# A change to a kernel

A Trainium2 kernel in Tile for eight cores. Each change is traced through the code before it is run; then its result is given, and at the end why.

## The inputs

From the reference program:

~~~python
kernel_name = 'mk_flamingo_gated_d1_seqx_r4_573a83'
~~~

The reference program's inputs, by name, type and shape, before any split over the cores:

~~~text
x: bfloat16 [16, 128, 256]
ctx_1024: bfloat16 [16, 128, 256]
g_xattn: bfloat16 [1]
g_ffn: bfloat16 [1]
L0_xattn_Wq: bfloat16 [256, 256]
L0_xattn_bq: bfloat16 [256]
L0_xattn_Wk: bfloat16 [256, 256]
L0_xattn_bk: bfloat16 [256]
L0_xattn_Wv: bfloat16 [256, 256]
L0_xattn_bv: bfloat16 [256]
L0_xattn_Wo: bfloat16 [256, 256]
L0_xattn_bo: bfloat16 [256]
L0_ffn_Wg: bfloat16 [256, 16]
L0_ffn_W1: bfloat16 [16, 256, 512]
L0_ffn_b1: bfloat16 [16, 512]
L0_ffn_W11: bfloat16 [16, 256, 512]
L0_ffn_b11: bfloat16 [16, 512]
L0_ffn_W2: bfloat16 [16, 512, 256]
L0_ffn_b2: bfloat16 [16, 256]
L0_ffn_Ws1: bfloat16 [256, 1024]
L0_ffn_bs1: bfloat16 [1024]
L0_ffn_Ws11: bfloat16 [256, 1024]
L0_ffn_bs11: bfloat16 [1024]
L0_ffn_Ws2: bfloat16 [1024, 256]
L0_ffn_bs2: bfloat16 [256]
~~~

## The kernel

This version passes the check below.

~~~python
import numpy as np
import concourse.bass as bass
import concourse.tile as tile
from concourse import mybir
from concourse.libnrt import (
    TRN2_NUM_CORES_PER_NODE as NODE,
    PhysicalAddress,
    get_dma_mask_from_physical,
    logical_to_physical_core_id,
)
from concourse.kernels.custom_comms.operand import DstId, remote_transfer
F32 = mybir.dt.float32
BF = mybir.dt.bfloat16
U16 = mybir.dt.uint16
U32 = mybir.dt.uint32
I32 = mybir.dt.int32
ALU = mybir.AluOpType
ACT = mybir.ActivationFunctionType
AX = mybir.AxisListType
C = 56
CAP = 56
NE = 16
G4 = 4
def input_shard_spec():
    a = ("core_a", "core_b", "hbm")
    return {"x": (a, None, None), "ctx_1024": (a, None, None)}
def _bf16_bits(a):
    return (np.ascontiguousarray(a, dtype=np.float32).view(np.uint32) >> 16).astype(np.uint16)
def kernel(tc, ins, outs):
    nc = tc.nc
    with tc.sbuf_pool(name="w", bufs=1) as wp, tc.sbuf_pool(name="s", bufs=1) as sp, \
            tc.psum_pool(name="ps", bufs=1) as pp:
        rx = [sp.tile([128, G4, 2, 2, C], BF, name=f"rx{i}") for i in range(2)]
        yr = [sp.tile([2 * C, 4, 256], BF, name=f"yr{i}") for i in range(2)]
        every = [sp.tile([128, 8, 256], BF, name=f"every{i}") for i in range(2)]
        with tc.collective(replica_groups=[list(range(8))], shared_outs=[t[:] for t in rx + yr + every], sems=8) as cc:
            with tc.manual_schedule():
                _body(tc, nc, ins, outs, wp, sp, pp, cc, rx, yr, every)
def _body(tc, nc, ins, outs, wp, sp, pp, cc, rx, yr, every):
    V, A, P, T, SP = nc.vector, nc.scalar, nc.gpsimd, nc.tensor, nc.sync
    out = outs[0]
    p = np.arange(128)
    cb_np = np.concatenate([(p[:, None] < p[None, :]), np.ones((128, 128)),
                            np.broadcast_to(np.arange(1, 129), (128, 128)), p[:, None]], 1)
    cf_np = np.concatenate([(p[:, None] // 16 % 4 == np.arange(8)[None, :]), np.broadcast_to(np.arange(16), (128, 16)),
                            np.broadcast_to(np.arange(1, 129), (128, 128))], 1).astype(np.float32)
    NB = cb_np.shape[1]
    cb_d = nc.inline_tensor(_bf16_bits(cb_np), name="cb16")
    cf_d = nc.inline_tensor(np.ascontiguousarray(cf_np), name="cf32")
    def st(shape, dt, name, bufs=None):
        if bufs:
            return sp.tile(shape, dt, name=name, tag=name, bufs=bufs)
        return sp.tile(shape, dt, name=name)
    def gen(dt=F32, tag="g", bufs=6):
        return pp.tile([128, 512] if dt == F32 else [128, 1024], dt, name=tag, tag=tag, bufs=bufs)
    def on_arms(f):
        for arm in tc.SwitchCoreId([mybir.EngineType.Pool], n=2 * NODE):
            phys_of = [logical_to_physical_core_id(lg, arm.node_id_4 & 1, trn_type="TRN2") for lg in range(NODE)]
            base = arm.logical % NODE
            base -= base % 8
            f(arm.logical % 8, phys_of[base:base + 8])
    def pick(ps, pd, n, taken):
        free = get_dma_mask_from_physical(ps, pd) & ~taken
        mine = [e for e in range(16) if free >> e & 1][:n]
        assert len(mine) == n
        return sum(1 << e for e in mine)
    def xfer(pd, mask, sem, src, dst):
        pa = PhysicalAddress.from_phys(pd)
        return remote_transfer(dst_ids=[DstId(rid=pa.rid, pnc=pa.pnc)], dma_engine_mask=mask, remote_sem=sem.sem, src=src, dst=dst)
    x = st([128, 2, 256], BF, "x")
    cx = st([128, 2, 256], BF, "cx")
    wraw = [st([128, 2, 256], BF, f"wraw{i}") for i in range(4)]
    cbu = st([128, NB], U16, "cb")
    idt = st([128, 128], BF, "idt")
    cf = st([128, 152], F32, "cf")
    cb, idb = cbu[:].bitcast(BF), idt[:]
    browa = st([128, 128], BF, "browa")
    browb = st([128, 128], BF, "browb")
    vpad = st([128, 256], BF, "vpad")
    gx = st([128, 2], BF, "gx")
    wg = st([128, 2, 16], BF, "wg")
    b2p = st([128, 256], BF, "b2p")
    b1p = st([128, 2, 512], BF, "b1p")
    qM = st([128, 2, 2, 256], BF, "qM")
    ws1 = wp.tile([128, 2, 1024], BF, name="ws1")
    ws11 = wp.tile([128, 2, 1024], BF, name="ws11")
    ws2 = wp.tile([128, 8, 256], BF, name="ws2")
    w1 = wp.tile([128, 4, 2, 512], BF, name="w1")
    w11 = wp.tile([128, 4, 2, 512], BF, name="w11")
    w2 = wp.tile([128, 4, 4, 256], BF, name="w2")
    wz = st([128, 128], BF, "wz")
    nhalf = st([128, 2], F32, "nhalf")
    G = st([128, 2, 128], BF, "G")
    msk = st([128, 2, 128], BF, "msk")
    va = st([128, 2, 16, 17], BF, "va")
    def wload(eng, i, n):
        eng.dma_start(out=wraw[i][:], in_=ins["L0_xattn_" + n][:, :].rearrange("(k p) d -> p k d", p=128))
    def rows(eng, dst, name):
        eng.dma_start(out=dst, in_=ins["L0_" + name][:].rearrange("(t p) -> t p", p=128))
    dmy = st([128, 1], F32, "dmy")
    V.memset(idt[:], 0.0)
    V.memset(wz[:], 0.0)
    P.affine_select(out=idb, in_=idb, compare_op=ALU.not_equal, fill=1.0, base=0, pattern=[[-1, 128]], channel_multiplier=1)
    V.memset(nhalf[:], -0.5)
    A.activation(dmy[:], nhalf[:, 0:1], ACT.Exp)
    V.memset(browa[:], 0.0)
    SP.dma_start(out=x[:], in_=ins["x"][:, :, :].rearrange("b t d -> t b d"))
    A.dma_start(out=cx[:], in_=ins["ctx_1024"][:, :, :].rearrange("b t d -> t b d"))
    wload(SP, 0, "Wk")
    wload(SP, 1, "Wq")
    rows(P, browa[2:4, :], "xattn_bk")
    rows(P, browa[0:2, :], "xattn_bq")
    SP.dma_start(out=cf[:, 0:24], in_=cf_d[:, 0:24])
    wload(SP, 2, "Wv")
    for t_ in (browb, vpad, b2p, G, msk):
        V.memset(t_[:], 0.0)
    V.memset(G[:, :, 16:17], 1.0)
    V.memset(va[:, :, :, 16:17], 1.0)
    V.memset(qM[:], 0.0)
    wload(SP, 3, "Wo")
    SP.dma_start(out=cbu[:], in_=cb_d[:, :])
    SP.dma_start(out=cf[:, 24:152], in_=cf_d[:, 24:152])
    SP.dma_start(out=gx[:, 0:1], in_=ins["g_xattn"][:].unsqueeze(0).to_broadcast([128, 1]))
    SP.dma_start(out=gx[:, 1:2], in_=ins["g_ffn"][:].unsqueeze(0).to_broadcast([128, 1]))
    SP.dma_start(out=wg[:], in_=ins["L0_ffn_Wg"][:, :].rearrange("(k p) e -> p k e", p=128))
    rows(SP, browb[0:8, :], "ffn_bs1")
    rows(SP, browb[8:16, :], "ffn_bs11")
    rows(SP, browb[48:50, :], "xattn_bv")
    rows(SP, browb[50:52, :], "xattn_bo")
    SP.dma_start(out=vpad[0:1, :], in_=ins["L0_xattn_bo"][:].unsqueeze(0))
    pid = SP.partition_id()
    e0 = (pid % G4) * 4
    for i, n in enumerate(["b1", "b11"]):
        SP.dma_start(out=browb[16 + 16 * i:32 + 16 * i, :], in_=ins["L0_ffn_" + n][bass.ds(e0, 4), :].rearrange("e (t p) -> (e t) p", p=128))
    SP.dma_start(out=ws1[:], in_=ins["L0_ffn_Ws1"][:, :].rearrange("(k p) h -> p k h", p=128))
    SP.dma_start(out=ws11[:], in_=ins["L0_ffn_Ws11"][:, :].rearrange("(k p) h -> p k h", p=128))
    SP.dma_start(out=ws2[:], in_=ins["L0_ffn_Ws2"][:, :].rearrange("(t p) d -> p t d", p=128))
    SP.dma_start(out=w1[:], in_=ins["L0_ffn_W1"][bass.ds(e0, 4)].rearrange("e (k p) h -> p e k h", p=128))
    SP.dma_start(out=w11[:], in_=ins["L0_ffn_W11"][bass.ds(e0, 4)].rearrange("e (k p) h -> p e k h", p=128))
    SP.dma_start(out=w2[:], in_=ins["L0_ffn_W2"][bass.ds(e0, 4)].rearrange("e (t p) d -> p e t d", p=128))
    SP.dma_start(out=b2p[0:16, :], in_=ins["L0_ffn_b2"][:, :])
    SP.dma_start(out=b2p[16:17, :], in_=ins["L0_ffn_bs2"][:].unsqueeze(0))
    tri_, ones_, iotac, ecol = (cb[:, 0:128], cb[:, 128:256], cb[:, 256:384], cb[:, 384:385])
    hmf, iota16, iotaf = cf[:, 0:8], cf[:, 8:24], cf[:, 24:152]
    wps = gen()
    def warm(n):
        for _ in range(n):
            T.matmul(wps[:].rearrange("p (r t) -> p r t", r=4), lhsT=wz[:], rhs=wz[:].unsqueeze(1).to_broadcast([128, 4, 128]), start=True, stop=True)
    warm(6)
    xn = st([128, 2, 256], BF, "xn")
    mva, rsa = st([128, 2, 2], F32, "mva"), st([128, 2], F32, "rsa")
    s6s = [st([128, 6], F32, f"s6{b}") for b in range(2)]
    for b in range(2):
        V.bn_stats(s6s[b][:], x[:, b, :])
    for b in range(2):
        V.bn_aggr(mva[:, b], s6s[b][:])
    V.tensor_scalar(rsa[:], mva[:, :, 1], 1e-5, None, op0=ALU.add)
    P.tensor_tensor(rsa[:], rsa[:], nhalf[:], op=ALU.pow)
    P.memset(b1p[:], 0.0)
    SP.dma_start(out=b1p[0:16, 0, :], in_=ins["L0_ffn_b1"][:, :])
    SP.dma_start(out=b1p[0:16, 1, :], in_=ins["L0_ffn_b11"][:, :])
    def tr4(src, dst, evac):
        t = gen(BF)
        for k in range(2):
            for o in range(2):
                T.transpose(t[:, k * 256 + o * 128:k * 256 + o * 128 + 128], src[:, o, k * 128:k * 128 + 128], idb)
        evac(dst[:], t[:, 0:512].rearrange("p (k t) -> p k t", k=2))
    wT = [st([128, 2, 256], BF, f"wT{i}") for i in range(4)]
    cT = st([128, 2, 256], BF, "cT")
    xT = st([128, 2, 256], BF, "xT")
    kT = st([128, 2, 256], BF, "kT")
    kM = st([128, 2, 4, 256], BF, "kM")
    bca = st([128, 4], F32, "bca")
    bvc = st([128, 2], BF, "bvc")
    def proj(wi, rhs, o):
        t = gen()
        for k in range(2):
            T.matmul(t[:, 0:256], lhsT=wT[wi][:, k, o * 128:o * 128 + 128], rhs=rhs[:, k, :], start=k == 0, stop=k == 1)
        return t
    tr4(wraw[0], wT[0], V.tensor_copy)
    tr4(cx, cT, A.copy)
    tr4(wraw[1], wT[1], A.copy)
    t = gen(BF)
    T.transpose(t[:, 0:128], browa[:], idb)
    for b in range(2):
        V.tensor_scalar(xn[:, b, :], x[:, b, :], mva[:, b, 0:1], rsa[:, b:b + 1], op0=ALU.subtract, op1=ALU.mult)
    V.tensor_copy(bca[:], t[:, 0:4])
    tk = [proj(0, cT, 0)]
    tr4(xn, xT, V.tensor_copy)
    tk.append(proj(0, cT, 1))
    warm(1)
    tq = [proj(1, xT, o) for o in range(2)]
    def k_out(o):
        A.activation(kT[:, o, :], tk[o][:, 0:256], ACT.Identity, bias=bca[:, 2 + o:3 + o])
    def q_out(o, f):
        h = slice(64 * f, 64 * f + 64)
        A.activation(qM[h, o, f, :], tq[o][h, 0:256], ACT.Identity, bias=bca[h, o:o + 1])
    k_out(0)
    q_out(0, 0)
    q_out(0, 1)
    k_out(1)
    def kmask(o, lo, hi):
        for h in range(4):
            V.tensor_scalar(kM[:, o, h, lo:hi], kT[:, o, lo:hi], hmf[:, h:h + 1], None, op0=ALU.mult)
    kmask(0, 0, 128)
    kmask(0, 128, 256)
    def vproj():
        tr4(wraw[2], wT[2], A.copy)
    def vproj2():
        t = gen()
        for b in range(2):
            for k in range(2):
                T.matmul(t[:, b * 256:b * 256 + 256], lhsT=cT[:, k, b * 128:b * 128 + 128], rhs=wT[2][:, k, :], start=k == 0, stop=k == 1)
        A.copy(va[:, :, :, 0:16], t[:].rearrange("p (b h d) -> p b h d", b=2, h=16))
    x1 = st([128, 2, 256], F32, "x1")
    tg = st([128, 2], F32, "tg")
    nms, pTs, aos = {}, {}, {}
    def s_max(i):
        b, g = divmod(i, 4)
        s_ps = gen()
        T.matmul(s_ps[:].rearrange("p (h t) -> p h t", h=4), lhsT=qM[:, g // 2, g % 2, b * 128:b * 128 + 128],
                 rhs=kM[:, g // 2, :, b * 128:b * 128 + 128], start=True, stop=True)
        nm = st([128, 4], BF, "nm", 4)
        V.tensor_reduce(nm[:], s_ps[:].rearrange("p (h t) -> p h t", h=4), axis=AX.X, op=ALU.max, negate=True)
        nms[i] = nm
    def s_exp(i):
        b, g = divmod(i, 4)
        stp = gen()
        for h in range(4):
            T.matmul(stp[:, h * 128:h * 128 + 128], lhsT=kM[:, g // 2, h, b * 128:b * 128 + 128],
                     rhs=qM[:, g // 2, g % 2, b * 128:b * 128 + 128], start=h == 0, stop=False, skip_group_check=True)
        for h in range(4):
            T.matmul(stp[:, h * 128:h * 128 + 128], lhsT=nms[i][:, h:h + 1].to_broadcast([128, 128]), rhs=idb, start=False, stop=h == 3, skip_group_check=True)
        pT = st([128, 4, 128], BF, "pT", 4)
        A.activation(pT[:], stp[:].rearrange("p (h t) -> p h t", h=4), ACT.Exp, scale=0.25)
        pTs[i] = pT
    def av(i):
        b, g = divmod(i, 4)
        if g == 0:
            aos[b] = gen(tag="ao", bufs=2)
        for h in range(4):
            hh = 4 * g + h
            T.matmul(aos[b][:, hh * 17:hh * 17 + 17], lhsT=pTs[i][:, h, :], rhs=va[:, b, hh, :], start=True, stop=True)
    ats, atT, ops = {}, {}, {}
    def norm(b):
        rec = st([128, 16], F32, "rec", 2)
        aov = aos[b][:, 0:272].rearrange("p (h d) -> p h d", d=17)
        V.reciprocal(rec[:], aov[:, :, 16])
        at = st([128, 16, 16], BF, "at", 2)
        V.tensor_tensor(at[:], aov[:, :, 0:16], rec[:].unsqueeze(2).to_broadcast([128, 16, 16]), op=ALU.mult)
        ats[b] = at
    xpb, obias = st([128, 2, 256], F32, "xpb"), st([128, 256], F32, "obias")
    def x_bias():
        t = gen()
        T.matmul(t[:, 0:256], lhsT=ones_, rhs=vpad[:], start=True, stop=False)
        for k in range(2):
            T.matmul(t[:, 0:256], lhsT=bvc[:, k:k + 1].to_broadcast([128, 128]), rhs=wT[3][:, k, :], start=False, stop=k == 1)
        A.activation(obias[:], t[:, 0:256], ACT.Identity, scale=tg[:, 0:1])
        P.tensor_tensor(xpb[:], x[:], obias[:].unsqueeze(1).to_broadcast([128, 2, 256]), op=ALU.add)
    def norm_t(b):
        t = gen(BF)
        for k in range(2):
            T.transpose(t[:, k * 128:k * 128 + 128], ats[b][:, 8 * k:8 * k + 8, :].rearrange("p h d -> p (h d)"), idb)
        aT = st([128, 2, 128], BF, "aT", 2)
        A.copy(aT[:], t[:, 0:256].rearrange("p (k t) -> p k t", k=2))
        atT[b] = aT
    def wo(b):
        ops[b] = gen()
        for k in range(2):
            T.matmul(ops[b][:, 0:256], lhsT=atT[b][:, k, :], rhs=wT[3][:, k, :], start=k == 0, stop=k == 1)
    def x1_nat(b):
        V.scalar_tensor_tensor(x1[:, b, :], ops[b][:, 0:256], tg[:, 0:1], xpb[:, b, :], op0=ALU.mult, op1=ALU.add)
    xTr = st([128, 2, 2, 128], F32, "xTr")
    tgb = st([128, 2], F32, "tgb")
    def x_raw_t():
        t = gen()
        for m in range(2):
            for k in range(2):
                T.matmul(t[:, m:m + 1], lhsT=wT[3][:, k, m * 128:m * 128 + 128], rhs=bvc[:, k:k + 1], start=k == 0, stop=k == 1)
        V.tensor_tensor(tgb[:], t[:, 0:2], bcb[:, 50:52], op=ALU.add)
        V.tensor_scalar(tgb[:], tgb[:], tg[:, 0:1], None, op0=ALU.mult)
        t = gen(BF)
        for m in range(2):
            for b in range(2):
                T.transpose(t[:, m * 256 + b * 128:m * 256 + b * 128 + 128], x[:, b, m * 128:m * 128 + 128], idb)
        return t
    def x_raw_t2(t):
        for m in range(2):
            A.activation(xTr[:, :, m, :], t[:, m * 256:m * 256 + 256].rearrange("p (b t) -> p b t", b=2), ACT.Identity, bias=tgb[:, m:m + 1])
    opT = {}
    def woT(b):
        t = gen()
        for m in range(2):
            for k in range(2):
                T.matmul(t[:, m * 128:m * 128 + 128], lhsT=wT[3][:, k, m * 128:m * 128 + 128], rhs=atT[b][:, k, :], start=k == 0, stop=k == 1)
        opT[b] = t
    def x1_tr(b):
        V.scalar_tensor_tensor(xfT[:, b], opT[b][:, 0:256].rearrange("p (m t) -> p m t", m=2), tg[:, 0:1], xTr[:, b], op0=ALU.mult, op1=ALU.add)
    xb = st([128, 2, 256], BF, "xb")
    xfT = st([128, 2, 2, 128], F32, "xfT")
    xbT = st([128, 2, 2, 128], BF, "xbT")
    oo = st([128, 2, 2, 16], BF, "oo")
    pos1 = st([128, 2, 16], BF, "pos1")
    wgf = st([128, 2, 16], F32, "wgf")
    S = st([128, 2, 16, C], BF, "S")
    Sg = st([128, 2, 16, C], BF, "Sg")
    mvb, rsb = st([128, 2, 2], F32, "mvb"), st([128, 2], F32, "rsb")
    lgs = {}
    m8t = st([128, 2, 8], F32, "m8t")
    def center_wg():
        t = gen()
        for k in range(2):
            T.matmul(t[:, 0:16], lhsT=ones_, rhs=wg[:, k, :], start=k == 0, stop=k == 1)
        V.scalar_tensor_tensor(wgf[:], t[:, 0:16].unsqueeze(1).to_broadcast([128, 2, 16]), -1 / 256, wg[:], op0=ALU.mult, op1=ALU.add)
    s6b = {}
    def ln2_s(b):
        s6b[b] = st([128, 6], F32, "s6b", 2)
        V.bn_stats(s6b[b][:], x1[:, b, :])
    def ln2_g(b):
        V.bn_aggr(mvb[:, b], s6b[b][:])
    def ln2_a(b):
        V.tensor_scalar(rsb[:, b:b + 1], mvb[:, b, 1:2], 1e-5, None, op0=ALU.add)
        P.tensor_tensor(rsb[:, b:b + 1], rsb[:, b:b + 1], nhalf[:, 0:1], op=ALU.pow)
    def ln2_b(b):
        V.tensor_scalar(xb[:, b, :], x1[:, b, :], mvb[:, b, 0:1], rsb[:, b:b + 1], op0=ALU.subtract, op1=ALU.mult)
    def xb_t(b):
        t = gen(BF)
        for k in range(2):
            T.transpose(t[:, k * 128:k * 128 + 128], xb[:, b, k * 128:k * 128 + 128], idb)
        A.copy(xbT[:, b], t[:, 0:256].rearrange("p (k t) -> p k t", k=2))
    def logits(b):
        lg = gen()
        for k in range(2):
            T.matmul(lg[:, 0:16], lhsT=xfT[:, b, k, :], rhs=wgf[:, k, :], start=k == 0, stop=k == 1)
        lgs[b] = lg
    i8s = {}
    def topk(b):
        V.max(m8t[:, b], lgs[b][:, 0:16])
    def topk2(b):
        i8s[b] = st([128, 8], U32, "i8", 2)
        V.max_index(i8s[b][:], m8t[:, b], lgs[b][:, 0:16])
    def topk3(b):
        V.tensor_tensor(oo[:, b], i8s[b][:, 0:2].unsqueeze(2).to_broadcast([128, 2, 16]), iota16.unsqueeze(1).to_broadcast([128, 2, 16]), op=ALU.is_equal)
    def topk4(b):
        V.tensor_tensor(msk[:, b, 0:16], oo[:, b, 0], oo[:, b, 1], op=ALU.add)
    pps = {}
    def position(b):
        t = gen()
        for k in range(2 * b):
            T.matmul(t[:, 0:16], lhsT=ones_, rhs=oo[:, 0, k], start=k == 0, stop=False)
        for k in range(2):
            T.matmul(t[:, 0:16], lhsT=tri_, rhs=oo[:, b, k], start=b == 0 and k == 0, stop=k == 1)
        pps[b] = t
    def position2(b):
        V.scalar_tensor_tensor(pos1[:, b, :], pps[b][:, 0:16], 1.0, msk[:, b, 0:16], op0=ALU.add, op1=ALU.mult)
    def build_S(b, c):
        V.tensor_tensor(S[:, b].rearrange("p (d l) s -> p d l s", d=4)[:, :, 2 * c:2 * c + 2],
                        pos1[:, b, :].rearrange("p (d l) -> p d l", d=4)[:, :, 2 * c:2 * c + 2].unsqueeze(3).to_broadcast([128, 4, 2, C]),
                        iotac[:, 0:C].unsqueeze(1).unsqueeze(1).to_broadcast([128, 4, 2, C]), op=ALU.is_equal)
    gk = st([128, 2, 2], F32, "gk")
    gd, gth = st([128, 2], F32, "gd"), st([128, 2], F32, "gth")
    go, ga = st([128, 2, 16], F32, "go"), st([128, 2, 16], F32, "ga")
    def gates_a():
        V.tensor_tensor(gd[:], m8t[:, :, 0], m8t[:, :, 1], op=ALU.subtract)
    def gates_c():
        V.tensor_scalar(gk[:, :, 0], gth[:], 0.5, 0.5, op0=ALU.mult, op1=ALU.add)
        V.tensor_scalar(gk[:, :, 1], gth[:], -0.5, 0.5, op0=ALU.mult, op1=ALU.add)
        P.tensor_tensor(go[:], oo[:, :, 1], gk[:, :, 1:2].to_broadcast([128, 2, 16]), op=ALU.mult)
        P.tensor_tensor(ga[:], oo[:, :, 0], gk[:, :, 0:1].to_broadcast([128, 2, 16]), op=ALU.mult)
        P.tensor_tensor(G[:, :, 0:16], go[:], ga[:], op=ALU.add)
    def build_Sg(b):
        P.tensor_tensor(Sg[:, b], S[:, b], G[:, b, 0:16].unsqueeze(2).to_broadcast([128, 16, C]), op=ALU.mult)
    bcb = st([128, 52], F32, "bcb")
    hs = st([128, 2, 8, 128], BF, "hs")
    def ffn1(dst, W1, W11, rhs, n, b1, b11, eng=None):
        t = gen()
        for k in range(2):
            T.matmul(t[:, 0:n], lhsT=W1(k), rhs=rhs(k), start=k == 0, stop=k == 1)
        for k in range(2):
            T.matmul(t[:, n:2 * n], lhsT=W11(k), rhs=rhs(k), start=k == 0, stop=k == 1)
        s = st([128, 256], BF, "sil", 4)
        A.activation(s[:, 0:n], t[:, 0:n], ACT.Silu, bias=b1)
        if eng is P:
            u = st([128, 128], BF, "gat", 4)
            A.activation(u[:], t[:, n:2 * n], ACT.Identity, bias=b11)
            P.tensor_tensor(dst, u[:], s[:, 0:n], op=ALU.mult)
        else:
            V.scalar_tensor_tensor(dst, t[:, n:2 * n], b11, s[:, 0:n], op0=ALU.add, op1=ALU.mult)
    def shared1(b, h, eng=None):
        ffn1(hs[:, b, h, :], lambda k: ws1[:, k, h * 128:h * 128 + 128], lambda k: ws11[:, k, h * 128:h * 128 + 128],
             lambda k: xbT[:, b, k, :], 128, bcb[:, h:h + 1], bcb[:, 8 + h:9 + h], eng)
    acc = []
    nb, bse = st([128, 4], F32, "nb"), st([128, 2], F32, "bse")
    nbb = st([128, 1], BF, "nbb")
    ux, tot = st([128, 16], F32, "ux"), st([128, 1], I32, "tot")
    def shared2(b, lo=0, hi=8):
        for h in range(lo, hi):
            T.matmul(acc[b][:, 0:256], lhsT=hs[:, b, h, :], rhs=ws2[:, h, :], start=h == 0, stop=False)
    gT = [st([128, 4, 2, 2, C], BF, f"gT{c}") for c in range(2)]
    gps = {}
    def gather(b, c):
        for m in range(2):
            if b == 0:
                gps[c, m] = gen()
            T.matmul(gps[c, m][:, 0:8 * C].rearrange("p (d l s) -> p d l s", d=4, l=2), lhsT=xb[:, b, m * 128:m * 128 + 128], rhs=S[:, b].rearrange("p (d l) s -> p d l s", d=4)[:, :, 2 * c:2 * c + 2], start=b == 0, stop=b == 1)
            if b == 1:
                (V.tensor_copy if c and not m else A.copy)(gT[c][:, :, m], gps[c, m][:, 0:8 * C].rearrange("p (d l s) -> p d l s", d=4, l=2))
    def dispatch(r, phys):
        base = r - r % 4
        for c in range(2):
            taken, tr = 0, []
            for d in range(4):
                mask = pick(phys[r], phys[base + d], 4, taken)
                taken |= mask
                tr.append(xfer(phys[base + d], mask, cc.sems[7 * c], gT[c][:, d].rearrange("p m l s -> p (m l s)"), rx[c][:, r % 4].rearrange("p m l s -> p (m l s)")))
            cc.remote_dma_fused(tr)
    for i in range(10):
        if i < 8:
            s_max(i)
        if i == 0:
            vproj()
            q_out(1, 0)
        if i == 1:
            kmask(1, 0, 256)
        if 1 <= i <= 8:
            s_exp(i - 1)
        if i == 1:
            q_out(1, 1)
            vproj2()
        if i == 1:
            A.activation(tg[:], gx[:], ACT.Tanh)
        if i >= 2:
            av(i - 2)
        if i == 2:
            tr4(wraw[3], wT[3], A.copy)
        if i == 3:
            center_wg()
            t = gen(BF)
            T.transpose(t[:, 0:128], browb[:], idb)
            A.copy(bcb[:], t[:, 0:52])
            V.tensor_copy(bvc[:], bcb[:, 48:50])
        if i == 4:
            xrt = x_raw_t()
        if i == 5:
            x_raw_t2(xrt)
            norm(0)
            x_bias()
        if i == 6:
            norm_t(0)
        if i == 7:
            woT(0)
            x1_tr(0)
            wo(0)
            x1_nat(0)
            ln2_s(0)
        if i == 8:
            A.activation(dmy[:], nhalf[:, 0:1], ACT.Silu)
            logits(0)
    ln2_g(0)
    topk(0)
    ln2_a(0)
    topk2(0)
    norm(1)
    topk3(0)
    ln2_b(0)
    topk4(0)
    warm(3)
    norm_t(1)
    position(0)
    warm(1)
    position2(0)
    build_S(0, 0)
    acc += [gen(tag="ao", bufs=2) for _ in range(2)]
    woT(1)
    wo(1)
    x1_tr(1)
    xb_t(0)
    x1_nat(1)
    warm(2)
    logits(1)
    ln2_s(1)
    shared1(0, 0, P)
    topk(1)
    ln2_g(1)
    topk2(1)
    ln2_a(1)
    topk3(1)
    topk4(1)
    shared1(0, 1, P)
    build_S(0, 1)
    position(1)
    cnt = gen()
    for b in range(2):
        T.matmul(cnt[:, 0:1], lhsT=msk[:, b, :], rhs=ones_[:, 0:1], start=b == 0, stop=b == 1)
    for h in range(2, 6):
        shared1(0, h, P)
    position2(1)
    build_S(1, 0)
    ln2_b(1)
    build_S(1, 1)
    V.tensor_scalar(nb[:, 0:1], cnt[:, 0:1], -float(CAP), 0.0, op0=ALU.add, op1=ALU.max)
    gates_a()
    V.tensor_scalar(nb[:, 1:2], nb[:, 0:1], 1 / 32, 0.484375, op0=ALU.mult, op1=ALU.add)
    V.tensor_tensor(gd[:], gd[:], rsb[:], op=ALU.mult)
    V.tensor_scalar(nb[:, 2:3], nb[:, 1:2], 8388608.0, -8388608.0, op0=ALU.add, op1=ALU.add)
    V.tensor_copy(nbb[:], nb[:, 2:3])
    gather(0, 0)
    gather(1, 0)
    gather(0, 1)
    gather(1, 1)
    on_arms(dispatch)
    A.activation(gth[:], gd[:], ACT.Tanh, scale=0.5)
    bs = gen()
    T.matmul(bs[:, 0:16], lhsT=nbb[:].to_broadcast([128, 128]), rhs=tri_[:, 0:16], start=True, stop=True)
    T.matmul(bs[:, 16:17], lhsT=tri_, rhs=nbb[:], start=True, stop=True)
    T.matmul(bs[:, 17:18], lhsT=ones_, rhs=nbb[:], start=True, stop=True)
    for c in range(2):
        cc.wait_inc(cc.sems[7 * c], 16, acquire=[rx[c][:]])
    xb_t(1)
    for h in range(6, 8):
        shared1(0, h)
    shared2(0, 0, 6)
    xs = st([128, 2, 16], F32, "xs")
    xo = st([128, 2, 16], F32, "xo")
    xk = st([128, 2, 3], F32, "xk")
    xw1 = [wp.tile([128, 2, 512], BF, name=f"xw1{j}") for j in range(4)]
    xw11 = [wp.tile([128, 2, 512], BF, name=f"xw11{j}") for j in range(4)]
    xw2 = [wp.tile([128, 4, 256], BF, name=f"xw2{j}") for j in range(4)]
    E1 = st([128, 128], BF, "E1")
    ea, eb = st([128, 128], BF, "ea"), st([128, 128], BF, "eb")
    eid = st([128, 4], I32, "eid")
    Se, Sge = st([128, 2, 128], BF, "Se"), st([128, 2, 128], BF, "Sge")
    gTe = st([128, 2, 128], BF, "gTe")
    he, sle = st([128, 4, 128], BF, "he"), st([128, 128], BF, "sle", 2)
    SgTe, yTe, ye = st([128, 2, 128], BF, "SgTe"), st([128, 2, 128], BF, "yTe"), st([128, 256], BF, "ye")
    eps = {}
    def x_plan_a():
        V.tensor_scalar(ea[:], iotaf, bse[:, 0:1], None, op0=ALU.is_gt)
    def x_plan_b():
        V.scalar_tensor_tensor(E1[:], iotaf, bse[:, 1:2], ea[:], op0=ALU.is_le, op1=ALU.mult)
    def x_plan_b2():
        eps[0] = gen()
        T.matmul(eps[0][:, 0:128], lhsT=ecol.to_broadcast([128, 128]), rhs=E1[:], start=True, stop=True)
    def x_plan_c():
        V.tensor_copy(eid[:], eps[0][:, 0:128].rearrange("p (j s) -> p j s", s=32)[:, :, 0])
        es = []
        for j in range(4):
            e = SP.value_load(eid[0:1, j:j + 1], min_val=0, max_val=NE - 1)
            es.append(e)
            SP.dma_start(out=xw1[j][:], in_=ins["L0_ffn_W1"][bass.ds(e, 1)].rearrange("e (k p) h -> p (e k) h", p=128))
            SP.dma_start(out=xw11[j][:], in_=ins["L0_ffn_W11"][bass.ds(e, 1)].rearrange("e (k p) h -> p (e k) h", p=128))
        for j, e in enumerate(es):
            SP.dma_start(out=xw2[j][:], in_=ins["L0_ffn_W2"][bass.ds(e, 1)].rearrange("e (t p) d -> p (e t) d", p=128))
    x_slots = [
        lambda: V.tensor_tensor(xs[:], pos1[:], ux[:].unsqueeze(1).to_broadcast([128, 2, 16]), op=ALU.add),
        lambda: V.scalar_tensor_tensor(xs[:], pos1[:], float(CAP), xs[:], op0=ALU.is_gt, op1=ALU.mult),
        lambda: V.tensor_tensor(xo[:], xs[:], oo[:, :, 0], op=ALU.mult),
        lambda: V.tensor_reduce(xk[:, :, 2], xs[:], axis=AX.X, op=ALU.add),
        lambda: V.tensor_reduce(xk[:, :, 0], xo[:], axis=AX.X, op=ALU.add),
        lambda: V.tensor_tensor(xk[:, :, 1], xk[:, :, 2], xk[:, :, 0], op=ALU.subtract),
    ]
    e0t, e1t = st([128, 2, 128], BF, "e0t"), st([128, 2, 128], BF, "e1t")
    def x_sel(b):
        it = iotaf
        V.tensor_scalar(e0t[:, b], it, xk[:, b, 0:1], None, op0=ALU.is_equal)
        V.tensor_scalar(e1t[:, b], it, xk[:, b, 1:2], None, op0=ALU.is_equal)
        P.tensor_tensor(Se[:, b], e0t[:, b], e1t[:, b], op=ALU.add)
        P.tensor_tensor(e0t[:, b], e0t[:, b], gk[:, b, 0:1].to_broadcast([128, 128]), op=ALU.mult)
        P.tensor_tensor(e1t[:, b], e1t[:, b], gk[:, b, 1:2].to_broadcast([128, 128]), op=ALU.mult)
        P.tensor_tensor(Sge[:, b], e0t[:, b], e1t[:, b], op=ALU.add)
    def x_gather():
        t = gen()
        for m in range(2):
            for b in range(2):
                T.matmul(t[:, m * 128:m * 128 + 128], lhsT=xb[:, b, m * 128:m * 128 + 128], rhs=Se[:, b], start=b == 0, stop=b == 1)
        A.copy(gTe[:], t[:, 0:256].rearrange("p (m s) -> p m s", m=2))
        t = gen(BF)
        for b in range(2):
            T.transpose(t[:, b * 128:b * 128 + 128], Sge[:, b], idb)
        V.tensor_copy(SgTe[:], t[:, 0:256].rearrange("p (b s) -> p b s", b=2))
    def x_ffn1(j):
        t = gen()
        for i, W in enumerate((xw1, xw11)):
            o = 128 * i
            T.matmul(t[:, o:o + 128], lhsT=b1p[:, i, j * 128:j * 128 + 128], rhs=E1[:], start=i == 0, stop=False, skip_group_check=True)
            for q in range(4):
                for k in range(2):
                    T.matmul(t[:, o + 32 * q:o + 32 * q + 32], lhsT=W[q][:, k, j * 128:j * 128 + 128], rhs=gTe[:, k, 32 * q:32 * q + 32],
                             start=False, stop=i == 1 and q == 3 and k == 1, skip_group_check=True)
        sl = st([128, 128], BF, "sle", 2)
        A.activation(sl[:], t[:, 0:128], ACT.Silu)
        V.tensor_tensor(he[:, j, :], t[:, 128:256], sl[:], op=ALU.mult)
    def x_ffn2():
        t = gen()
        for j in range(4):
            for q in range(4):
                for m in range(2):
                    T.matmul(t[:, m * 128 + 32 * q:m * 128 + 32 * q + 32], lhsT=xw2[q][:, j, m * 128:m * 128 + 128], rhs=he[:, j, 32 * q:32 * q + 32],
                             start=j == 0 and q == 0 and m == 0, stop=j == 3 and q == 3 and m == 1, skip_group_check=True)
        A.copy(yTe[:], t[:, 0:256].rearrange("p (m s) -> p m s", m=2))
    def x_ffn3():
        t = gen(BF)
        for m in range(2):
            T.transpose(t[:, m * 128:m * 128 + 128], yTe[:, m], idb)
        V.tensor_copy(ye[:], t[:, 0:256])
    V.tensor_scalar(bse[:, 0:1], bs[:, 16:17], 32.0, None, op0=ALU.mult)
    V.tensor_scalar(ux[:], bs[:, 0:16], 32.0, -float(CAP), op0=ALU.mult, op1=ALU.add)
    V.tensor_copy(tot[:], bs[:, 17:18])
    V.tensor_scalar(bse[:, 1:2], nb[:, 2:3], 32.0, bse[:, 0:1], op0=ALU.mult, op1=ALU.add)
    gates_c()
    build_Sg(0)
    build_Sg(1)
    x_plan_a()
    shared1(1, 0)
    x_slots[0]()
    x_plan_b()
    shared1(1, 1)
    x_slots[1]()
    shared1(1, 2)
    shared2(0, 6, 8)
    shared1(1, 3)
    x_slots[2]()
    x_slots[3]()
    shared1(1, 4)
    x_plan_b2()
    shared1(1, 5)
    x_plan_c()
    x_slots[4]()
    shared1(1, 6)
    x_slots[5]()
    shared1(1, 7)
    GT = st([128, 2, 128], BF, "GT")
    def gate_bias():
        t = gen(BF)
        for b in range(2):
            T.transpose(t[:, b * 128:b * 128 + 128], G[:, b, :], idb)
        V.tensor_copy(GT[:], t[:, 0:256].rearrange("p (b t) -> p b t", b=2))
    def gate_bias2():
        for b in range(2):
            T.matmul(acc[b][:, 0:256], lhsT=GT[:, b], rhs=b2p[:], start=False, stop=False)
    SgT = st([2 * C, 8, 256], BF, "SgT")
    def sgt(q):
        t = gen(BF)
        for j in range(2):
            for b in range(2):
                T.transpose(t[0:2 * C, j * 256 + b * 128:j * 256 + b * 128 + 128], Sg[:, b].rearrange("p e s -> p (e s)")[:, (2 * q + j) * 2 * C:(2 * q + j + 1) * 2 * C], idb)
        A.copy(SgT[:, 2 * q:2 * q + 2], t[0:2 * C, 0:512].rearrange("p (j t) -> p j t", j=2))
    ys = [st([2 * C, 2, 2, 256], BF, f"y{c}") for c in range(2)]
    def ret(half):
        def f(r, phys):
            first = r - r % 4
            taken, tr = 0, []
            for s in range(4):
                for par in range(2):
                    mask = pick(phys[r], phys[first + s], 2, taken)
                    taken |= mask
                    tr.append(xfer(phys[first + s], mask, cc.sems[1 + half], ys[s // 2][C * (s % 2):C * (s % 2) + C, half, par, :],
                                   yr[half][C * par:C * par + C, r % 4, :]))
            cc.remote_dma_fused(tr)
        on_arms(f)
    hx = {}
    def ex1(l, j):
        if j == 0:
            hx[l] = st([128, 4, 4 * C], BF, "h", 3)
        ffn1(hx[l][:, j, :], lambda k: w1[:, l, k, j * 128:j * 128 + 128], lambda k: w11[:, l, k, j * 128:j * 128 + 128],
             lambda k: rx[l // 2][:, :, k, l % 2, :], 4 * C, bcb[:, 16 + l * 4 + j:17 + l * 4 + j], bcb[:, 32 + l * 4 + j:33 + l * 4 + j])
    yps = {}
    def ex2(l):
        for c in range(2):
            yp = gen()
            for j in range(4):
                T.matmul(yp[0:2 * C, 0:256], lhsT=hx[l][:, j, c * 2 * C:c * 2 * C + 2 * C], rhs=w2[:, l, j, :], start=j == 0, stop=j == 3)
            yps[c] = yp
    def ex3(l):
        V.tensor_copy(ys[0][:, l // 2, l % 2, :], yps[0][0:2 * C, 0:256])
        A.copy(ys[1][:, l // 2, l % 2, :], yps[1][0:2 * C, 0:256])
    ex1(0, 0)
    ex1(0, 1)
    shared2(1)
    ex1(0, 2)
    ex1(0, 3)
    x_sel(0)
    ex1(1, 0)
    x_sel(1)
    ex1(1, 1)
    sgt(0)
    ex2(0)
    ex1(1, 2)
    ex3(0)
    gate_bias()
    ex1(1, 3)
    sgt(1)
    ex1(2, 0)
    ex1(2, 1)
    gate_bias2()
    sgt(2)
    ex2(1)
    ex1(2, 2)
    ex3(1)
    ret(0)
    ex1(2, 3)
    sgt(3)
    ex1(3, 0)
    x_gather()
    ex1(3, 1)
    ex2(2)
    ex1(3, 2)
    ex3(2)
    ex1(3, 3)
    x_ffn1(0)
    x_ffn1(1)
    ex2(3)
    ex3(3)
    ret(1)
    for half in range(2):
        cc.wait_inc(cc.sems[1 + half], 16, acquire=[yr[half][:]])
    def scatter(b, half):
        for q in range(4):
            T.matmul(acc[b][:, 0:256], lhsT=SgT[:, 2 * q + half, b * 128:b * 128 + 128], rhs=yr[half][:, q, :], start=False, stop=False)
    def x_scatter(b):
        T.matmul(acc[b][:, 0:256], lhsT=SgTe[:, b], rhs=ye[:], start=False, stop=True)
    x_ffn1(2)
    x_ffn1(3)
    scatter(0, 0)
    x_ffn2()
    scatter(1, 0)
    sTo, hTo = st([32, 2, 128], BF, "sTo"), st([128, 4, 32], BF, "hTo")
    slo, gTo = st([128, 4, 32], BF, "slo"), st([128, 2, 32], BF, "gTo")
    yTo, yo, eo = st([128, 2, 32], BF, "yTo"), st([32, 256], BF, "yo"), st([128, 32], BF, "eo")
    eo2 = st([128, 2, 32], BF, "eo2")
    so, sgo = st([128, 2, 32], BF, "so"), st([128, 2, 32], BF, "sgo")
    w1o, w11o, w2o = wp.tile([128, 2, 512], BF, name="w1o"), wp.tile([128, 2, 512], BF, name="w11o"), wp.tile([128, 4, 256], BF, name="w2o")
    n_extra = nc.values_load(tot[0:1, 0:1], min_val=0, max_val=16)
    with tc.If(n_extra > 4):
        it = iotaf[:, 0:32]
        V.tensor_scalar(bse[:], bse[:], -96.0, None, op0=ALU.add)
        V.tensor_scalar(xk[:], xk[:], -96.0, None, op0=ALU.add)
        with tc.For_i(4, n_extra):
            V.tensor_scalar(bse[:], bse[:], -32.0, None, op0=ALU.add)
            V.tensor_scalar(xk[:], xk[:], -32.0, None, op0=ALU.add)
            V.tensor_scalar(eo[:], it, bse[:, 0:1], None, op0=ALU.is_gt)
            V.scalar_tensor_tensor(eo[:], it, bse[:, 1:2], eo[:], op0=ALU.is_le, op1=ALU.mult)
            t = gen()
            T.matmul(t[:, 0:1], lhsT=ecol.to_broadcast([128, 128]), rhs=eo[:, 0:1], start=True, stop=True)
            V.tensor_copy(eid[:, 0:1], t[:, 0:1])
            e = SP.value_load(eid[0:1, 0:1], min_val=0, max_val=NE - 1)
            SP.dma_start(out=w1o[:], in_=ins["L0_ffn_W1"][bass.ds(e, 1)].rearrange("e (k p) h -> p (e k) h", p=128))
            SP.dma_start(out=w11o[:], in_=ins["L0_ffn_W11"][bass.ds(e, 1)].rearrange("e (k p) h -> p (e k) h", p=128))
            SP.dma_start(out=w2o[:], in_=ins["L0_ffn_W2"][bass.ds(e, 1)].rearrange("e (t p) d -> p (e t) d", p=128))
            for b in range(2):
                V.tensor_scalar(so[:, b], it, xk[:, b, 0:1], None, op0=ALU.is_equal)
                V.tensor_scalar(sgo[:, b], it, xk[:, b, 1:2], None, op0=ALU.is_equal)
                V.scalar_tensor_tensor(eo2[:, b], sgo[:, b], gk[:, b, 1:2], sgo[:, b], op0=ALU.mult, op1=ALU.mult)
                V.tensor_tensor(sgo[:, b], sgo[:, b], so[:, b], op=ALU.add)
                V.scalar_tensor_tensor(so[:, b], so[:, b], gk[:, b, 0:1], eo2[:, b], op0=ALU.mult, op1=ALU.add)
            t = gen()
            for m in range(2):
                for b in range(2):
                    T.matmul(t[:, m * 32:m * 32 + 32], lhsT=xb[:, b, m * 128:m * 128 + 128], rhs=sgo[:, b], start=b == 0, stop=b == 1)
            V.tensor_copy(gTo[:], t[:, 0:64].rearrange("p (m s) -> p m s", m=2))
            t = gen(BF)
            for b in range(2):
                T.transpose(t[0:32, b * 128:b * 128 + 128], so[:, b], idb)
            V.tensor_copy(sTo[:], t[0:32, 0:256].rearrange("p (b t) -> p b t", b=2))
            t = gen()
            for i, W in enumerate((w1o, w11o)):
                for j in range(4):
                    o = i * 128 + j * 32
                    T.matmul(t[:, o:o + 32], lhsT=b1p[:, i, j * 128:j * 128 + 128], rhs=eo[:], start=True, stop=False)
                    for k in range(2):
                        T.matmul(t[:, o:o + 32], lhsT=W[:, k, j * 128:j * 128 + 128], rhs=gTo[:, k], start=False, stop=k == 1)
            A.activation(slo[:], t[:, 0:128].rearrange("p (j s) -> p j s", j=4), ACT.Silu)
            V.tensor_tensor(hTo[:], t[:, 128:256].rearrange("p (j s) -> p j s", j=4), slo[:], op=ALU.mult)
            t = gen()
            for m in range(2):
                for j in range(4):
                    T.matmul(t[:, m * 32:m * 32 + 32], lhsT=w2o[:, j, m * 128:m * 128 + 128], rhs=hTo[:, j], start=j == 0, stop=j == 3)
            V.tensor_copy(yTo[:], t[:, 0:64].rearrange("p (m s) -> p m s", m=2))
            t = gen(BF)
            for m in range(2):
                T.transpose(t[0:32, m * 128:m * 128 + 128], yTo[:, m], idb)
            V.tensor_copy(yo[:], t[0:32, 0:256])
            for b in range(2):
                t = gen()
                T.matmul(t[:, 0:256], lhsT=sTo[:, b], rhs=yo[:], start=True, stop=True)
                V.scalar_tensor_tensor(x1[:, b, :], t[:, 0:256], tg[:, 1:2], x1[:, b, :], op0=ALU.mult, op1=ALU.add)
    x_ffn3()
    mine = st([128, 2, 256], BF, "mine")
    dst = out[:, :, :].rearrange("(r b) t d -> b t r d", b=2)
    def send(r, phys):
        for b in range(2):
            near, far = cc.sems[3 + 2 * b], cc.sems[4 + 2 * b]
            if r == 0:
                cc.wait_inc(near, 3 * 16, acquire=[every[b][:, 0:4]])
                cc.wait_inc(far, 4 * 8, acquire=[every[b][:, 4:8]])
            else:
                n = 16 if r < 4 else 8
                cc.remote_dma_fused([xfer(phys[0], pick(phys[r], phys[0], n, 0), near if r < 4 else far, mine[:, b, :], every[b][:, r, :])])
    for b in range(2):
        scatter(b, 1)
        x_scatter(b)
        V.scalar_tensor_tensor(mine[:, b, :], acc[b][:, 0:256], tg[:, 1:2], x1[:, b, :], op0=ALU.mult, op1=ALU.add)
    on_arms(send)
    for b in range(2):
        SP.dma_start(out=dst[b, :, 0, :], in_=mine[:, b], cond=pid == 0)
    for b in range(2):
        SP.dma_start(out=dst[b, :, 1:4, :], in_=every[b][:, 1:4], cond=pid == 0)
        SP.dma_start(out=dst[b, :, 4:8, :], in_=every[b][:, 4:8], cond=pid == 0)
~~~

## The check

Each version is built for the chip and then run in the instruction-level simulator with its race detector on. The run must end, and the outputs must be finite and agree with the reference within bounds. A version can fail by a data race, a semaphore race, a deadlock, NaN or inf, wrong values, a read of memory that it has not written, or a refusal by the build. The simulator fills memory that was never written with NaN and refuses most reads of bytes that still belong to an earlier tile. Tile gives a tile its slot at its first write; tiles of one tag take their slots in the order in which the code first writes them, while other ready work may be reordered; a deadlock over slots is found when the kernel is built.

## Change 1, to the kernel above

~~~diff
--- before.py
+++ after.py
@@ -51,7 +51,12 @@
         if bufs:
             return sp.tile(shape, dt, name=name, tag=name, bufs=bufs)
         return sp.tile(shape, dt, name=name)
-    def gen(dt=F32, tag="g", bufs=6):
+    rings, turn = {"g": range(6), "s": (0, 1), "t": (2, 3)}, {"g": 0, "s": 0, "t": 0}
+    def gen(dt=F32, tag="g", bufs=1):
+        if tag in rings:
+            i = rings[tag][turn[tag] % len(rings[tag])]
+            turn[tag] += 1
+            tag = f"g{i}"
         return pp.tile([128, 512] if dt == F32 else [128, 1024], dt, name=tag, tag=tag, bufs=bufs)
     def on_arms(f):
         for arm in tc.SwitchCoreId([mybir.EngineType.Pool], n=2 * NODE):
@@ -142,8 +147,8 @@
     SP.dma_start(out=b2p[16:17, :], in_=ins["L0_ffn_bs2"][:].unsqueeze(0))
     tri_, ones_, iotac, ecol = (cb[:, 0:128], cb[:, 128:256], cb[:, 256:384], cb[:, 384:385])
     hmf, iota16, iotaf = cf[:, 0:8], cf[:, 8:24], cf[:, 24:152]
-    wps = gen()
     def warm(n):
+        wps = gen()
         for _ in range(n):
             T.matmul(wps[:].rearrange("p (r t) -> p r t", r=4), lhsT=wz[:], rhs=wz[:].unsqueeze(1).to_broadcast([128, 4, 128]), start=True, stop=True)
     warm(6)
@@ -185,8 +190,8 @@
     for b in range(2):
         V.tensor_scalar(xn[:, b, :], x[:, b, :], mva[:, b, 0:1], rsa[:, b:b + 1], op0=ALU.subtract, op1=ALU.mult)
     V.tensor_copy(bca[:], t[:, 0:4])
+    tr4(xn, xT, V.tensor_copy)
     tk = [proj(0, cT, 0)]
-    tr4(xn, xT, V.tensor_copy)
     tk.append(proj(0, cT, 1))
     warm(1)
     tq = [proj(1, xT, o) for o in range(2)]
@@ -217,7 +222,7 @@
     nms, pTs, aos = {}, {}, {}
     def s_max(i):
         b, g = divmod(i, 4)
-        s_ps = gen()
+        s_ps = gen(tag="s")
         T.matmul(s_ps[:].rearrange("p (h t) -> p h t", h=4), lhsT=qM[:, g // 2, g % 2, b * 128:b * 128 + 128],
                  rhs=kM[:, g // 2, :, b * 128:b * 128 + 128], start=True, stop=True)
         nm = st([128, 4], BF, "nm", 4)
@@ -225,7 +230,7 @@
         nms[i] = nm
     def s_exp(i):
         b, g = divmod(i, 4)
-        stp = gen()
+        stp = gen(tag="t")
         for h in range(4):
             T.matmul(stp[:, h * 128:h * 128 + 128], lhsT=kM[:, g // 2, h, b * 128:b * 128 + 128],
                      rhs=qM[:, g // 2, g % 2, b * 128:b * 128 + 128], start=h == 0, stop=False, skip_group_check=True)
@@ -414,23 +419,24 @@
                 taken |= mask
                 tr.append(xfer(phys[base + d], mask, cc.sems[7 * c], gT[c][:, d].rearrange("p m l s -> p (m l s)"), rx[c][:, r % 4].rearrange("p m l s -> p (m l s)")))
             cc.remote_dma_fused(tr)
+    rings["g"], turn["g"] = (5, 4), 0
+    order = (0, 1, 4, 2, 3, 5, 6, 7)
     for i in range(10):
         if i < 8:
-            s_max(i)
+            s_max(order[i])
         if i == 0:
             vproj()
             q_out(1, 0)
         if i == 1:
             kmask(1, 0, 256)
         if 1 <= i <= 8:
-            s_exp(i - 1)
+            s_exp(order[i - 1])
         if i == 1:
             q_out(1, 1)
             vproj2()
-        if i == 1:
             A.activation(tg[:], gx[:], ACT.Tanh)
         if i >= 2:
-            av(i - 2)
+            av(order[i - 2])
         if i == 2:
             tr4(wraw[3], wT[3], A.copy)
         if i == 3:
@@ -443,19 +449,20 @@
             xrt = x_raw_t()
         if i == 5:
             x_raw_t2(xrt)
-            norm(0)
             x_bias()
         if i == 6:
+            norm(0)
+        if i == 7:
             norm_t(0)
-        if i == 7:
+        if i == 8:
             woT(0)
             x1_tr(0)
             wo(0)
             x1_nat(0)
             ln2_s(0)
-        if i == 8:
             A.activation(dmy[:], nhalf[:, 0:1], ACT.Silu)
-            logits(0)
+    rings["g"] = range(6)
+    logits(0)
     ln2_g(0)
     topk(0)
     ln2_a(0)
~~~

### Trace

1. The hunks in order.
 - `gen`: the PSUM tag `g` with `bufs=6` becomes six tags `g0`..`g5` with `bufs=1`, picked by `rings`/`turn`. `ao` stays outside `rings`.
 - `warm`: `wps = gen()` moves inside, so each call has its own tile.
 - `tr4(xn, xT, ...)` moves ahead of `tk = [proj(0, cT, 0)]`.
 - `s_max` uses ring `s` (g0, g1); `s_exp` uses ring `t` (g2, g3).
 - Before the loop, `rings["g"], turn["g"] = (5, 4), 0`, plus `order = (0, 1, 4, 2, 3, 5, 6, 7)`, which indexes `s_max`, `s_exp` and `av`.
 - The second `if i == 1:` is dropped, so `A.activation(tg...)` joins the preceding `i == 1` block.
 - `norm(0)` moves to i=6, `norm_t(0)` to i=7, the `woT(0)` block to i=8. `logits(0)` moves after the loop, behind `rings["g"] = range(6)`.

2. Space and names. Each `gen` tile is 512 fp32 or 1024 bf16, which is 2 KiB, one bank. Six tags of one bank plus `gen(tag="ao", bufs=2)` make 8 banks, or 16 KiB per partition. The Trainium skill's PSUM page gives 8 banks of 2 KiB, so it fits exactly, as before. The `ao` calls pass `bufs=2` explicitly, so the new default of 1 does not reach them. `rings` and `turn` are mutated, not rebound, inside `gen`, and `range(6)` can be indexed. No Python fault.

3. With one buffer per tag, a tile whose later access is written after the next same-tag tile's first write can deadlock. Does this occur before the loop? Turn by turn: `warm(6)` g0; `tr4(wraw[0])` g1; `tr4(cx)` g2; `tr4(wraw[1])` g3; the `browa` transpose g4; `tr4(xn)` g5; `tk[0]` g0; `tk[1]` g1; `warm(1)` g2; `tq[0]` g3; `tq[1]` g4. The `browa` tile's last read is `V.tensor_copy(bca[:], t[:, 0:4])`, written before `tq[1]`. Each `tr4` tile is evacuated inside its own call. The moved `tr4(xn)` needs `xn`, whose `V.tensor_scalar` lines precede it. No later access remains behind a reuse here.

4. Left live at loop entry: `tk` is finished by `k_out(0)` and `k_out(1)`, and `tq[0]` by `q_out(0, 0)` and `q_out(0, 1)`. `tq[1]` in g4 is still wanted by `q_out(1, 0)` at i=0 and `q_out(1, 1)` at i=1. Does anything claim g4 first? The `g` ring is now (5, 4): `vproj()` at i=0 takes g5. The second claim is `vproj2()` at i=1, on g4, written immediately after `q_out(1, 1)`. Its matmul therefore waits on an ACT read already ahead of it in program order. With the order (4, 5) this would have failed; as printed it closes.

5. The rest of the loop's `g` ring:
 - i=2: `tr4(wraw[3])` g5.
 - i=3: `center_wg` g4, read by the `wgf` line; the `browb` transpose g5, read by `A.copy(bcb[:], ...)`.
 - i=4: `x_raw_t` first tile g4, read by the `tgb` line; second tile g5, kept as `xrt`.
 - i=5: `x_raw_t2(xrt)` reads g5; `x_bias` takes g4.
 - i=7: `norm_t(0)` g5, after that read.
 - i=8: `woT(0)` g4, read by `x1_tr(0)`; `wo(0)` g5, after `A.copy(aT[:], ...)`, and read by `x1_nat(0)`.

 The one tile held across trips, `xrt`, has no intervening g5 claim. Eleven turns used.

6. Score rings. `s_max` takes g0, g1 alternately over trips 0..7, and each tile is consumed by its own `V.tensor_reduce`. The first g0 claim follows `k_out(0)`, the first g1 claim `k_out(1)`. `s_exp` takes g2 at i=1 (previous user `warm(1)`, no readers), g3 at i=2 (after the `tq[0]` reads), and so on; its Exp read is in the same call. Two TensorE writers in turn, warm then scores, share a bank, but matmuls start and complete in program order by the PSUM page, and all use the whole array rather than different row tiles.

7. The new order: are the operands ready?
 - i=1, item 1: `qM[:, 0, 1]`, from `q_out(0, 1)` before the loop.
 - i=2, item 4 (b=1, g=0): `kM[:, 0, :, 128:256]`, written by `kmask(0, 128, 256)`; `qM[:, 0, 0, 128:256]` from `q_out(0, 0)`.
 - i=3, item 2 (g=2): `qM[:, 1, 0]` from i=0 and `kM[:, 1]` from `kmask(1, 0, 256)` at i=1.
 - i=4, item 3: `qM[:, 1, 1]` from i=1.
 - Item 7 reads buffers already filled.

 `nms` and `pTs` are keyed by item; each is produced one trip before its use, inside four-slot rings. All eight items appear once.

8. `av` runs items 0,1,4,2,3,5,6,7 on trips 2..9. Items 0 and 4 have g=0, so `aos[0]` is created at trip 2 and `aos[1]` at trip 4, before items 5..7. Writes to `aos[0]` (items 2, 3) then continue with `aos[1]` partly filled. They are different banks, and every matmul has `start=True, stop=True` on its own 17 columns, so cleared bits destroy no sum. `va` is written by `vproj2` at i=1, before `av(0)`.

 Is `norm(0)` early? Item 3 is `order[4]`, trip 6, and the `av` line stands above `if i == 6`. The four heads' groups are complete. `norm(1)` comes after trip 9's `av(7)`.

9. Moved consumers. `x_bias` no longer follows `norm(0)`, but it reads only `vpad`, `bvc`, `wT[3]`, `tg` and `x`, all written by i=3. `x1_tr(0)` reads `xTr` from i=5; `x1_nat(0)` reads `xpb` from i=5. `logits(0)` follows `x1_tr(0)`, which writes `xfT[:, 0]`. `tg` is still written once, at i=1.

10. After the loop, turn 11 mod 6 is 5. `logits(0)` g5; `warm(3)` g0; `norm_t(1)` g1; `position(0)` g2; `warm(1)` g3; `woT(1)` g4; `wo(1)` g5, by which time `topk2(0)` has read `lgs[0]`. Then `xb_t(0)` g0; `warm(2)` g1; `logits(1)` g2; `shared1` g3, g4; `position(1)` g5; `cnt` g0; four `shared1` g1..g4, where g2 comes after `topk2(1)`. `gather(0, 0)` needs g5 and g0: `position2(1)` and the `nb[:, 0:1]` line reading `cnt` are both earlier. `gather(0, 1)` takes g1, g2; `bs` g3; `xb_t(1)` g4; `shared1(0, 6..7)` g5, g0; `shared1(1, 0..1)` g1, g2. The next g3 is `shared1(1, 2)`, after all three lines that read `bs`. Closed.

11. Later holds. `x_plan_b2` g0, then one `shared1` on g1, then `x_plan_c` reads g0. `ex2(l)` holds two tiles over only one `ex1` before `ex3(l)`, against six slots. `x_gather`, `x_ffn1` and `x_ffn2` consume their own tiles. The `For_i` body makes eight tiles, each read before the next `t = gen()` is written, so wrapping over six tags holds nothing open.

12. `acc` still takes the two `ao` slots: `norm(0)` and `norm(1)` are written before `shared2(0, 0, 6)` and `shared2(1)`. No `cc.sems` index, wait or transfer changed.

13. Every slot wait points backwards in program order, so no cycle forms. Arithmetic is unchanged apart from order between independent heads. The riskiest access is `vproj2` reusing g4 while `tq[1]` lives there; `q_out(1, 1)` directly above it closes that. The forecast is a pass.

Verdict before the run: it passes the check (chance of passing: 94 in 100).

### Result

The version passed the check.

## Why change 1 passed

A near version deadlocked:

~~~text
concourse.bass_interp.DeadlockException: Deadlock detected!
Tile g0_250 (needed by I-251, InstMatmult from kernel.py::183) is waiting for a slot of tag 'g0' (without tag= or offset=, a tile's tag is its name) of pool 'ps' (bufs=1); all of that tag's slots are held by g0_190.
If the tiles on a line above must be live at the same time, raise bufs= for their tag or give some of them another tag.
Core 0, ins I-252, InstMatmult from kernel.py::183 deadlocked waiting for instruction I-251, InstMatmult from kernel.py::183 to start in instruction I-252
[cut]
~~~

From that version to this one:

~~~diff
--- before.py
+++ after.py
@@ -148,6 +148,6 @@
     tri_, ones_, iotac, ecol = (cb[:, 0:128], cb[:, 128:256], cb[:, 256:384], cb[:, 384:385])
     hmf, iota16, iotaf = cf[:, 0:8], cf[:, 8:24], cf[:, 24:152]
-    wps = gen()
     def warm(n):
+        wps = gen()
         for _ in range(n):
             T.matmul(wps[:].rearrange("p (r t) -> p r t", r=4), lhsT=wz[:], rhs=wz[:].unsqueeze(1).to_broadcast([128, 4, 128]), start=True, stop=True)
@@ -420,5 +420,5 @@
                 tr.append(xfer(phys[base + d], mask, cc.sems[7 * c], gT[c][:, d].rearrange("p m l s -> p (m l s)"), rx[c][:, r % 4].rearrange("p m l s -> p (m l s)")))
             cc.remote_dma_fused(tr)
-    rings["g"], turn["g"] = (4, 5), 0
+    rings["g"], turn["g"] = (5, 4), 0
     order = (0, 1, 4, 2, 3, 5, 6, 7)
     for i in range(10):
~~~

Giving each bank its own tag with `bufs=1` means a tile can get its slot only after every access to the tag's previous holder. A tile used again after the ring wraps therefore blocks it.

The easiest break was `wps`. In the near version `wps = gen()` stood outside `warm`, so the first `g` turn, g0, stayed live until the last `warm` call. Turns two to six are the `tr4` calls on `wraw[0]`, `cx` and `wraw[1]`, the `browa` transpose (g4) and `tr4(xn, xT, ...)` (g5). The seventh, `tk = [proj(0, cT, 0)]`, returns to g0. The message says g0_250, needed by a matmul at line 183, waits while g0 is held by g0_190. Counted from the hunk header, line 183 is the `T.matmul` in `proj`, so the waiting tile is `tk[0]`; the only earlier g0 tile is `wps`. `warm(1)`, later in the code, still writes `wps`, and under `tc.manual_schedule()` it cannot go ahead of the waiting `T.matmul`, so the slot is never released.

With `wps = gen()` inside `warm`, the first tile ends with `warm(6)`. In the first kernel `wps` was also outside, but tag `g` had six slots and other tiles could take the remaining five.

The extra turn in `warm(1)` also puts `tq[1]` in g4. `rings["g"], turn["g"] = (5, 4), 0` gives `vproj` g5, and `vproj2` takes g4 only after `q_out(1, 1)`. The pair (4, 5) with the new `warm` was not run.

The slot rule comes from the statement of Tile under "The check" and from the message.

On a chip. No chip run of this version is shown, and a pass in the simulator leaves that open.

The trace in hindsight. The forecast was right. Step 3 decided it: its recount gives `warm(6)` g0 and `tk[0]` g0 with nothing later using the first tile. It does not spell out the hazard of one `wps` shared by all calls. Step 4 closes the other half of the near version's difference.

Four slips, none bearing on the result. Step 2: inside `gen` only `turn` is mutated; `rings` is only read there, and its entry for `g` is replaced before and after the loop. Step 9: `x_bias` does not read only the five operands listed; it also reads `ones_`, which the load of `cbu` fills before the loop. Step 1: "The second `if i == 1:` is dropped"; there were three in the loop and the third was dropped. Step 11: "over only one `ex1`" holds for `ex2(0)` to `ex2(2)`; between `ex2(3)` and `ex3(3)` there is none.

The pass settles that no slot cycle forms as printed. Step 4's "With the order (4, 5) this would have failed" was not run: the near version stopped at g0, and its `tq[1]` would have been in g3.

To carry over. When a shared PSUM tag is split into one-buffer tags taken in rotation, list the turns and check that each tile's last access is written before its tag comes round again, starting with any tile kept across helper calls.
